# A change to a kernel

A Trainium2 kernel in raw Bass. Each change is traced through the code before it is run; then its result is given, and at the end why.

## The inputs

From the reference program:

~~~python
kernel_name = 'mk_decoder_postln_d1_seqx_r4_b80d73'
~~~

The reference program's inputs, by name, type and shape:

~~~text
x: float32 [2, 1024, 256]
ctx_1024: float32 [2, 64, 256]
mask_BxS2_ik0: int32 [2, 64]
L0_attn_qkv_w: float32 [768, 256]
L0_attn_qkv_b: float32 [768]
L0_attn_out_w: float32 [256, 256]
L0_attn_out_b: float32 [256]
L0_xattn_Wq: float32 [256, 256]
L0_xattn_Wk: float32 [256, 256]
L0_xattn_Wv: float32 [256, 256]
L0_xattn_Wo: float32 [256, 256]
L0_ffn_router_w: float32 [256, 16]
L0_ffn_router_b: float32 [16]
L0_ffn_w1: float32 [16, 256, 512]
L0_ffn_b1: float32 [16, 512]
L0_ffn_w2: float32 [16, 512, 256]
L0_ffn_b2: float32 [16, 256]
~~~

## The kernel

This version passes the check below. Parts that the changes do not touch are left out, as marked.

~~~python
from contextlib import ExitStack
import concourse.bass as bass
from concourse import mybir
from concourse.alu_op_type import AluOpType as ALU
F32 = mybir.dt.float32
F32R = mybir.dt.float32r
I32 = mybir.dt.int32
U32 = mybir.dt.uint32
ACT = mybir.ActivationFunctionType
AX = mybir.AxisListType
ds = bass.ds
P = 128
B, S, D = 2, 1024, 256
KD = D // P
NT = B * S // P
TPB = S // P
HEADS, DK, SK = 16, 16, 64
HPC = P // DK
PAIRS = HEADS // 2
VW = DK + 1
LG = PAIRS * 2 * VW
E, K, I = 16, 4, 512
KI = I // P
CAP = B * S
SLOT = 256
RW = D + 16
TOKENS = B * S
LEAST = (TOKENS * K) // SLOT
PAIRS_LEAST = LEAST // 2
PAIRS_MOST = (LEAST + E) // 2
NSTEP = 2 * PAIRS_MOST
SUM_BANKS = 5
EPS = 1e-5
NEG = -10000.0
HIDDEN = NEG * 4.0
POOL_SETUP = 23
TABLE_STEPS = 17
KEEP_OK, VO_OK, SETUP_DVE = 2, 13, 15
DRAIN = NT - 3
BIAS = 2
def done(t):
    return t + 1 + BIAS
def freed(t):
    return t + 1
def upto(t, ahead):
    return min(t + ahead, NT - 1) if isinstance(t, int) else t + ahead
def pipeline(eng, n, stages, drain=None):
    depth = max(skew for skew, _ in stages)
    first = depth + depth % 2 + 2
    pairs = (n - first) // 2
    def static(t):
        for skew, fn in stages:
            if 0 <= t - skew < n:
                fn(t - skew, (t - skew) % 2, (t - skew) // 2)
    for t in range(first):
        static(t)
    if pairs > 0:
        with eng.Fori(first // 2, first // 2 + pairs) as i:
            for q in range(2):
                for skew, fn in stages:
                    par = (q - skew) % 2
                    half = (q - skew - par) // 2
                    fn(i * 2 + (q - skew), par, i + half)
    start = first + 2 * max(pairs, 0)
    if drain:
        following = {fn: start - skew for skew, fn in stages}
        stages = drain
    for t in range(start, n + depth):
        if not drain:
            static(t)
            continue
        for skew, fn in stages:
            if following[fn] <= t - skew < n:
                fn(t - skew, (t - skew) % 2, (t - skew) // 2)
                following[fn] = t - skew + 1
def pipeline_upto(eng, more, stages):
    depth = max(skew for skew, _ in stages)
    first = depth + depth % 2 + 2
    for t in range(first):
        for skew, fn in stages:
            if t >= skew:
                fn(t - skew, (t - skew) % 2, (t - skew) // 2)
    with eng.Fori(first // 2, PAIRS_MOST) as i:
        with eng.If(i < more + PAIRS_LEAST):
            for q in range(2):
                for skew, fn in stages:
                    par = (q - skew) % 2
                    fn(i * 2 + (q - skew), par, i + (q - skew - par) // 2)
    for q in range(depth):
        for skew, fn in stages:
            if q < skew:
                par = (q - skew) % 2
                fn(more * 2 + (2 * PAIRS_LEAST + q - skew), par, more + (PAIRS_LEAST + (q - skew - par) // 2))
def decoder_layer(nc, x, ctx, mask, qkv_w, qkv_b, out_w, out_b, wq, wk, wv, wo,
                  router_w, router_b, w1, b1, w2, b2, out):
    xg_dram = nc.dram_tensor("expert_rows", [E * CAP + SLOT, RW], F32, kind="Internal").ap()
    sum_dram = nc.dram_tensor("expert_sum", [TOKENS + SLOT, D], F32, kind="Internal").ap()
# ... lines 98 to 101 left out
    with ExitStack() as stack:
        names = []
        def sem(name):
            return stack.enter_context(nc.semaphore(name))
        def count(name):
            s = sem(name)
            names.append(s)
            return s
        def sb(name, shape, dt=F32, where=stack):
            return where.enter_context(nc.sbuf_tensor(name, shape, dt))
        ps = stack.enter_context(nc.psum_tensor("ps", [P, 8, 512], F32))
# ... lines 113 to 138 left out
        def sbe(name, shape, dt=F32):
            return sb(name, shape, dt, early)
# ... lines 141 to 202 left out
        def sbs(name, shape, dt=F32):
            return sb(name, shape, dt, setup)
# ... lines 205 to 218 left out
        def sbl(name, shape, dt=F32):
            return sb(name, shape, dt, late)
# ... lines 221 to 269 left out
        cinv = count("cinv"); co = count("co"); cot = count("cot"); coc = count("coc")
        cy = count("cy"); cres = count("cres"); cbns = count("cbns"); cbna = count("cbna")
# ... lines 272 to 274 left out
        lif = count("lif"); loh = count("loh"); lmk = count("lmk"); lws = count("lws"); lwi = count("lwi")
        lw = count("lw"); pos_ps = count("pos_ps"); lpos = count("lpos"); lcar = count("lcar"); lohp = count("lohp"); lsl = count("lsl")
        lidx = count("lidx"); xdc = count("xdc"); x2k = count("x2k"); dest = count("dest")
        sc_dma = [[sem(f"sc_dma{p}{r}") for r in range(K)] for p in range(2)]
# ... lines 279 to 289 left out
        st_o = sem("st_o")
        def mm3(pe, o, ah, al, bh, bl, first, last):
            pe.matmul(o, ah, bh, start=first, stop=False)
            pe.matmul(o, ah, bl, start=False, stop=False)
            return pe.matmul(o, al, bh, start=False, stop=last)
# ... lines 295 to 297 left out
        def _(sp):
# ... lines 299 to 305 left out
            def load_x(t, p, k):
                sp.wait_ge(xT_ps, freed(t))
                sp.wait_ge(xres, freed(t))
                sp.dma_start(x_in[:, p], x_rows[ds(t * 2 * P, 2 * P), :].rearrange("(a p) d -> p a d", p=P)).then_inc(ld_x[p], 16)
            pipeline(sp, NT // 2, [(0, load_x)])
            sp.wait_ge(z_ok, 1)
            with sp.Fori(0, E * CAP // (4 * SLOT)) as i:
# ... lines 313 to 348 left out
        def _(pool):
# ... lines 350 to 379 left out
            pool.tensor_copy(zeros[:, :, D], spare_i[:]).then_inc(z_ok, 1)
            pool.memset(vb[:], 0.0).then_inc(mask_ok, 1)
            pool.wait_ge(c_dve, KEEP_OK)
            pool.tensor_scalar(hide[:], keep[0:1], -1.0, -HIDDEN, ALU.add, ALU.mult).then_inc(mask_ok, 1)
            pool.tensor_copy(ones_r[:], ones[:]).then_inc(mask_ok, 1)
            pool.tensor_copy(tri_r[:], tri[:]).then_inc(mask_ok, 1)
            pool.wait_ge(mask_ok, 4)
            for b in range(B):
                pool.tensor_copy(hide_r[:, b], hide[:, b].unsqueeze(1).broadcast_to([1, HPC, SK])).then_inc(mask_ok, 1)
            def residual(t, p, k):
                if isinstance(t, int) and t == 0:
                    pool.wait_ge(c_dve, VO_OK)
                pool.wait_ge(ld_x[p], 16 * k + 16)
                pool.tensor_tensor(x_all[:, ds(t * 2, 2), :], x_in[:, p], vo[:].unsqueeze(1).broadcast_to([P, 2, D]), ALU.add).then_inc(xres, 1)
            pipeline(pool, NT // 2, [(0, residual)])
            pool.wait_ge(c_dve, SETUP_DVE)
            kv = 0
            def kv_step(ins, kv):
                ins.then_inc(kv_ok, 1)
                pool.wait_ge(kv_ok, kv + 1)
                return kv + 1
            for b in range(B):
# ... lines 402 to 409 left out
            def root(t, p, k):
                pool.wait_ge(var, done(t))
                pool.tensor_tensor(rstd[:, p:p + 1], ve[:, p:p + 1], mhalf[:], ALU.pow).then_inc(rst, 1)
            def keep_x1(t, p, k):
                pool.wait_ge(x1, done(t))
                pool.tensor_copy(x_all[:, ds(t, 1), :], xs[:, ds(p, 1), :]).then_inc(x1k, 1)
            pipeline(pool, NT, [(0, root), (0, keep_x1)])
            def causal(t, p, k):
                if isinstance(t, int) and t < B:
                    pool.wait_ge(first_ok, t + 1)
                    pool.affine_select(prob[:, p].rearrange("p (h k) -> p h k", k=SK), prob[:, p].rearrange("p (h k) -> p h k", k=SK),
                                       [[0, HEADS], [-1, SK]], ALU.is_ge, HIDDEN, base=0, channel_multiplier=1).then_inc(causal_ok, 1)
            def root2(t, p, k):
                pool.wait_ge(cvar, done(t))
                pool.tensor_tensor(rstd[:, p:p + 1], ve[:, p:p + 1], mhalf[:], ALU.pow).then_inc(crst, 1)
            def dispatch(t, p, k):
                pool.wait_ge(lidx, done(t))
                pool.wait_ge(dest, done(t))
                pool.wait_ge(lw, done(t))
                pool.wait_ge(xdc, done(t))
                pool.sem_inc(passed, 1)
                for r in range(K):
                    pool.indirect_dma_start(
                        out=xg_dram, out_offset=bass.IndirectOffsetOnAxis(ap=idx[:, p, r:r + 1], axis=0),
                        in_=xd[:, p, r], in_offset=None).then_inc(sc_dma[p][r], 16)
            pool.wait_ge(ld_zero, 16 * (E * CAP // (4 * SLOT) + 2))
            pipeline(pool, NT, [(1, causal), (3, root2), (6, dispatch)],
                     drain=[(3, root2), (6, dispatch), (5, dispatch)])
            def split_w2(t, p, k):
                pool.wait_ge(w2h, done(t))
                pool.wait_ge(yps, freed(t))
                pool.tensor_tensor(w2_l[:, p], w2f[:, p], f(w2_h[:, p]), ALU.subtract).then_inc(w2l, 1)
            def results(t, p, k):
                pool.wait_ge(yok, done(t))
                pool.wait_ge(hmrow, done(t))
                if isinstance(t, int) and t == 0:
                    pool.wait_ge(ld_sum, 16 * (NT // 2))
                else:
                    for c in range(2):
                        pool.wait_ge(st_y[1 - p][c], 16 * k + 16 * p)
                pool.sem_inc(passed, 1)
                for c in range(2):
                    pool.indirect_dma_start(
                        out=sum_dram, out_offset=bass.IndirectOffsetOnAxis(ap=home_row[:, p, c:c + 1], axis=0),
                        in_=yb[:, p, c], in_offset=None, compute_op=ALU.add).then_inc(st_y[p][c], 16)
            pool.wait_ge(tb, 1)
            more = pool.value_load(more_pairs[0:1, 0:1], min_val=0, max_val=PAIRS_MOST - PAIRS_LEAST)
# ... lines 457 to 463 left out
        def _(pe):
            def turn(bank, w):
                for kc in range(KD):
                    for ko in range(KD):
                        mm = pe.transpose(ps[:, bank, kc * D + ko * P:kc * D + (ko + 1) * P],
                                          w[:, ko, kc * P:(kc + 1) * P], ident[:])
                mm.then_inc(c_pe, 1)
# ... lines 471 to 514 left out
            def turn_x(t, p, k):
                pe.wait_ge(ld_x[p], 16 * k + 16)
                pe.wait_ge(sTl, freed(t))
                for kc in range(KD):
                    for a in range(2):
                        mm = pe.transpose(ps[:, p, (kc * 2 + a) * P:(kc * 2 + a + 1) * P], x_in[:, p, a, kc * P:(kc + 1) * P], ident[:])
                mm.then_inc(xT_ps, 1)
            def values(t, p, k):
                pe.wait_ge(sTl, done(t))
                pe.wait_ge(sTh, done(t))
                pe.wait_ge(vl, freed(t))
                for a in range(2):
                    for kc in range(KD):
                        mm = mm3(pe, ps[:, 2 + p, a * D:(a + 1) * D], sT_h[:, p, kc, a], sT_l[:, p, kc, a],
                                 wvo_h[:, kc], wvo_l[:, kc], kc == 0, kc == KD - 1)
                mm.then_inc(v_ps, 1)
            pipeline(pe, NT // 2, [(0, turn_x), (1, values)])
            pe.wait_ge(vl, done(NT // 2 - 1))
            pe.wait_ge(vh, done(NT // 2 - 1))
            pe.wait_ge(xTl, done(NT // 2 - 1))
            def query(t, p, k):
                if p:
                    return
                pe.wait_ge(ql, freed(k) + 1)
                for jc in range(KD):
                    for ic in range(KD):
                        mm = mm3(pe, ps[:, 6, jc * 2 * P:(jc + 1) * 2 * P],
                                 a_h[:, ic, jc * P:(jc + 1) * P], a_l[:, ic, jc * P:(jc + 1) * P],
                                 xT_h[:, ic, ds(t * P, 2 * P)], xT_l[:, ic, ds(t * P, 2 * P)], ic == 0, ic == KD - 1)
                mm.then_inc(q_ps, 1)
            def scores(t, p, k):
                pe.wait_ge(ql, done(k))
                pe.wait_ge(qh, done(k))
                pe.wait_ge(ex, freed(t))
                b = t // TPB
                for jc in range(KD):
                    for kh in range(2):
                        mm = mm3(pe, ps[:, 2 * p + kh, :], q_h[:, jc, p], q_l[:, jc, p],
                                 xT_h[:, jc, ds(b * S + kh * 512, 512)], xT_l[:, jc, ds(b * S + kh * 512, 512)],
                                 jc == 0, jc == KD - 1)
                mm.then_inc(s_ps, 1)
            def turn_p(t, p, k):
                pe.wait_ge(ex, done(t))
                pe.wait_ge(ptl, freed(t) + 1)
                for kt in range(TPB):
                    mm = pe.transpose(ps[:, 4 + kt // 4, (kt % 4) * P:(kt % 4 + 1) * P],
                                      prob[:, p, kt * P:(kt + 1) * P], ident[:])
                mm.then_inc(tp, 1)
            def attend(t, p, k):
                pe.wait_ge(ptl, done(t))
                pe.wait_ge(pth, done(t))
                pe.wait_ge(x1c, freed(t) + 1)
                b = t // TPB
                for kt in range(TPB):
                    mm = mm3(pe, ps[:, 7, 0:D], pT_h[:, kt], pT_l[:, kt],
                             v_h[:, ds(b * TPB + kt, 1), :].rearrange("p a d -> p (a d)"),
                             v_l[:, ds(b * TPB + kt, 1), :].rearrange("p a d -> p (a d)"), kt == 0, kt == TPB - 1)
                mm.then_inc(o_ps, 1)
            def turn_x1(t, p, k):
                pe.wait_ge(x1, done(t))
                for kc in range(KD):
                    mm = pe.transpose(ps[:, 7, D + kc * P:D + (kc + 1) * P], xs[:, p, kc * P:(kc + 1) * P], ident[:])
                mm.then_inc(t1, 1)
            pipeline(pe, NT, [(2, turn_p), (1, scores), (3, turn_x1), (0, query), (2, attend)])
            pe.wait_ge(x1c, done(NT - 1))
            pe.wait_ge(kv_ok, B * (KD + 4))
            pe.wait_ge(mask_ok, 4 + B)
            def cquery(t, p, k):
                pe.wait_ge(cqc, freed(t) + 1)
                if not (isinstance(t, int) and t < 4):
                    pe.wait_ge(x2t, done(t - 4))
                for oc in range(KD):
                    for ic in range(KD):
                        mm = pe.matmul(ps[:, 4, oc * P:(oc + 1) * P], wqT[:, ic, oc * P:(oc + 1) * P],
                                       x1T[:, ic, ds(p * S + k * P, P)], start=ic == 0, stop=ic == KD - 1)
                mm.then_inc(cq_ps, 1)
            def cscores(t, p, k):
                pe.wait_ge(cqc, done(t))
                pe.wait_ge(csub, freed(t) + 1)
                for hc in range(KD):
                    pe.matmul(ps[:, hc], cq[:, p, hc], kb[:, p * KD + hc].rearrange("p h k -> p (h k)"), start=True, stop=False)
                    mm = pe.matmul(ps[:, hc], ones_r[0:1], hide_r[:, p].rearrange("p h k -> p (h k)"), start=False, stop=True)
                mm.then_inc(cs_ps, 1)
            def cturn_p(t, p, k):
                pe.wait_ge(cex, done(t))
                pe.wait_ge(cpc, freed(t) + 1)
                for g in range(PAIRS):
                    mm = pe.transpose(ps[:, 2 + g // 4, (g % 4) * P:(g % 4 + 1) * P],
                                      prob[:, p, g * P:(g + 1) * P], ident[:])
                mm.then_inc(ctp, 1)
            def cattend(t, p, k):
                pe.wait_ge(cpc, done(t))
                pe.wait_ge(co, freed(t) + 1)
                if not (isinstance(t, int) and t < 3):
                    pe.wait_ge(lgb, done(t - 3))
                for g in range(PAIRS):
                    mm = pe.matmul(ps[:, 5, g * 2 * VW:(g + 1) * 2 * VW], cpT[:, g], vb[:, p, g], start=True, stop=True)
                mm.then_inc(co_ps, 1)
            def turn_o(t, p, k):
                pe.wait_ge(co, done(t))
                pe.wait_ge(coc, freed(t) + 1)
                for kc in range(KD):
                    mm = pe.transpose(ps[:, 6, kc * P:(kc + 1) * P], octx[:, p, kc * P:(kc + 1) * P], ident[:])
                mm.then_inc(cot, 1)
            def project(t, p, k):
                pe.wait_ge(coc, done(t))
                pe.wait_ge(cres, freed(t) + 1)
                if not (isinstance(t, int) and t < 4):
                    before = 3 if isinstance(t, int) and t >= DRAIN else 4
                    pe.wait_ge(lcar, done(t - before))
                for kc in range(KD):
                    mm = pe.matmul(ps[:, 7, 0:D], oT[:, kc], woT[:, kc], start=kc == 0, stop=kc == KD - 1)
                mm.then_inc(cy, 1)
            def turn_x2(t, p, k):
                pe.wait_ge(x2, done(t))
                pe.wait_ge(x2t, freed(t) + 1)
                pe.wait_ge(cqc, done(upto(t, 3)))
                for kc in range(KD):
                    mm = pe.transpose(ps[:, 4, D + kc * P:D + (kc + 1) * P], xs[:, p, kc * P:(kc + 1) * P], ident[:])
                mm.then_inc(t2, 1)
            def logits(t, p, k):
                pe.wait_ge(x2t, done(t))
                pe.wait_ge(lgb, freed(t) + 1)
                pe.wait_ge(co, done(upto(t, 1)))
                for kc in range(KD):
                    mm = pe.matmul(ps[:, 5, LG:LG + E], x2T[:, p, kc], rw[:, kc], start=kc == 0, stop=kc == KD - 1)
                mm.then_inc(lg_ps, 1)
            def positions(t, p, k):
                pe.wait_ge(lmk, done(t))
                pe.wait_ge(lcar, freed(t) + 1)
                pe.wait_ge(cres, done(upto(t, 2)))
                pe.matmul(ps[:, 7, D:D + E], tri_r[:], mk[:, p], start=True, stop=True)
                pe.matmul(ps[:, 7, D + E:D + 2 * E], ones_r[:], mk[:, p], start=True, stop=True).then_inc(pos_ps, 1)
            pipeline(pe, NT, [(1, cscores), (3, turn_o), (4, turn_x2), (2, cturn_p), (6, positions), (3, project),
                              (0, cquery), (4, logits), (2, cattend)],
                     drain=[(6, positions), (1, cscores), (3, turn_o), (4, turn_x2), (2, cturn_p), (3, project),
                            (5, positions), (4, logits), (2, cattend)])
            pe.wait_ge(lcar, done(NT - 1))
            pe.wait_ge(csub, done(NT - 1))
            pe.wait_ge(cpc, done(NT - 1))
            pe.wait_ge(cqc, done(NT - 1))
            pe.wait_ge(lgb, done(NT - 1))
            pe.wait_ge(x2t, done(NT - 1))
            pe.wait_ge(ld_b2, 16)
            pe.wait_ge(lsh, done(NT - 1))
            for g in range(NT // 4):
                if g >= 2:
                    pe.wait_ge(sh_act, g - 1)
                for t in range(4 * g, 4 * g + 4):
# ... lines 664 to 677 left out
            def turn_g(t, p, k):
                pe.wait_ge(f_x[p], 16 * k + 16)
                pe.wait_ge(gtl, freed(t))
                for c in range(2):
                    for kc in range(KD):
                        mm = pe.transpose(ps[:, p, kc * SLOT + c * P:kc * SLOT + (c + 1) * P],
                                          xg[:, p, c, kc * P:(kc + 1) * P], ident[:])
                mm.then_inc(gt, 1)
# ... lines 686 to 696 left out
            def down(t, p, k):
                pe.wait_ge(hl, done(t))
                pe.wait_ge(hh, done(t))
                pe.wait_ge(w2l, done(t))
                pe.wait_ge(yok, freed(t))
                for c in range(2):
                    for j in range(KI):
                        mm = mm3(pe, ps[:, 6 + p, c * D:(c + 1) * D], h_h[:, p, j, c * P:(c + 1) * P],
                                 h_l[:, p, j, c * P:(c + 1) * P], w2_h[:, p, j], w2_l[:, p, j], j == 0, j == KI - 1)
                mm.then_inc(yps, 1)
# ... lines 707 to 709 left out
        def _(act):
# ... lines 711 to 728 left out
            def x_high(t, p, k):
                act.wait_ge(xT_ps, done(t))
                act.wait_ge(v_ps, freed(t))
                act.activation(sT_h[:, p].rearrange("p k a c -> p (k a c)"), ps[:, p], ACT.Copy).then_inc(sTh, 1)
                act.activation(xT_h[:, :, ds(t * 2 * P, 2 * P)], ps[:, p].rearrange("p (k c) -> p k c", k=KD), ACT.Copy).then_inc(xTh, 1)
            def v_high(t, p, k):
                act.wait_ge(v_ps, done(t))
                act.activation(v_h[:, ds(t * 2, 2), :].rearrange("p a d -> p (a d)"), ps[:, 2 + p], ACT.Copy).then_inc(vh, 1)
            pipeline(act, NT // 2, [(0, x_high), (1, v_high)])
            def q_high(t, p, k):
                if p:
                    return
                act.wait_ge(q_ps, done(k))
                act.wait_ge(s_ps, freed(t) + 1)
                for jc in range(KD):
                    ins = act.activation(q_h[:, jc].rearrange("p a c -> p (a c)"), ps[:, 6, jc * 2 * P:(jc + 1) * 2 * P], ACT.Identity,
                                         bias=u[:, jc:jc + 1])
                ins.then_inc(qh, 1)
            def p_high(t, p, k):
                act.wait_ge(tp, done(t))
                act.wait_ge(o_ps, freed(t) + 1)
                act.activation(pT_h[:].rearrange("p k c -> p (k c)"), ps[:, 4:6].rearrange("p b c -> p (b c)"),
                               ACT.Copy).then_inc(pth, 1)
            def exps(t, p, k):
                act.wait_ge(mxs, done(t))
                act.wait_ge(s_ps, done(t))
                act.wait_ge(tp, freed(t))
                act.wait_ge(ri, freed(t))
                act.activation(prob[:, p], ps[:, 2 * p:2 * p + 2].rearrange("p b c -> p (b c)"), ACT.Exp,
                               bias=nmaxs[:, p:p + 1], scale=1.0 / 16.0, accum_out=rsum[:, p:p + 1]).then_inc(ex, 1)
            def x1_turned(t, p, k):
                act.wait_ge(t1, done(t))
                act.activation(x1T[:, :, ds(t * P, P)], ps[:, 7, D:2 * D].rearrange("p (k c) -> p k c", c=P),
                               ACT.Copy).then_inc(x1c, 1)
            pipeline(act, NT, [(2, p_high), (3, x1_turned), (0, q_high), (1, exps)])
            def q_out(t, p, k):
                act.wait_ge(cq_ps, done(t))
                act.wait_ge(cs_ps, freed(t))
                act.activation(cq[:, p].rearrange("p k c -> p (k c)"), ps[:, 4, 0:D], ACT.Copy).then_inc(cqc, 1)
            def p_out(t, p, k):
                act.wait_ge(ctp, done(t))
                act.wait_ge(co_ps, freed(t) + 1)
                act.activation(cpT[:].rearrange("p k c -> p (k c)"), ps[:, 2:4].rearrange("p b c -> p (b c)"),
                               ACT.Copy).then_inc(cpc, 1)
            def o_out(t, p, k):
                act.wait_ge(cot, done(t))
                act.wait_ge(cy, freed(t) + 1)
                act.activation(oT[:].rearrange("p k c -> p (k c)"), ps[:, 6, 0:D], ACT.Copy).then_inc(coc, 1)
            def cexps(t, p, k):
                act.wait_ge(csub, done(t))
                act.activation(prob[:, p], prob[:, p], ACT.Exp, scale=0.25).then_inc(cex, 1)
            def x2_turned(t, p, k):
                act.wait_ge(t2, done(t))
                act.wait_ge(lg_ps, freed(t))
                act.activation(x2T[:, p].rearrange("p k c -> p (k c)"), ps[:, 4, D:2 * D], ACT.Copy).then_inc(x2t, 1)
            def keep_x2(t, p, k):
                act.wait_ge(x2, done(t))
                act.activation(x_all[:, ds(p * TPB + k, 1), :], xs[:, ds(p, 1), :], ACT.Copy).then_inc(x2k, 1)
            def pack(t, p, k):
                act.wait_ge(x2k, done(t))
                if not (isinstance(t, int) and t < 2):
                    for r in range(K):
                        act.wait_ge(sc_dma[p][r], 16 * k)
                act.sem_inc(passed, 1)
                act.activation(xd[:, p, :, 0:D], x_all[:, ds(p * TPB + k, 1), :].broadcast_to([P, K, D]), ACT.Copy).then_inc(xdc, 1)
            def rexps(t, p, k):
                act.wait_ge(lmx, done(t))
                act.activation(lexp[:, p], lg[:, p], ACT.Exp, bias=lmax[:, p:p + 1], accum_out=lsum[:, p:p + 1]).then_inc(lex, 1)
            pipeline(act, NT, [(3, o_out), (4, x2_turned), (2, p_out), (1, cexps), (0, q_out), (5, pack), (4, keep_x2), (4, rexps)],
                     drain=[(3, o_out), (4, x2_turned), (2, p_out), (1, cexps), (5, pack), (4, keep_x2), (4, rexps)])
            for g in range(NT // 4):
                act.wait_ge(sh_pe, g + 1)
                act.activation(shT[:, 4 * g:4 * g + 4].rearrange("e t c -> e (t c)"), ps[0:E, g % 2], ACT.Copy).then_inc(sh_act, 1)
            for m in range(NT // 2):
                act.wait_ge(xb, m + 1)
                act.dma_start(sum_dram[m * 2 * P:(m + 1) * 2 * P, :].rearrange("(a p) d -> p a d", p=P), x_all[:, 2 * m:2 * m + 2]).then_inc(ld_sum, 16)
            def y_out(t, p, k):
                act.wait_ge(yps, done(t))
                act.wait_ge(hmon, done(t))
                if not (isinstance(t, int) and t < 2):
                    for c in range(2):
                        act.wait_ge(st_y[p][c], 16 * k)
                act.sem_inc(passed, 1)
                for c in range(2):
                    ins = act.activation(yb[:, p, c], ps[:, 6 + p, c * D:(c + 1) * D], ACT.Copy, scale=home_on[:, p, c, 1:2])
                ins.then_inc(yok, 1)
            def g_high(t, p, k):
                act.wait_ge(gt, done(t))
                act.wait_ge(hps, freed(t))
                act.activation(gT_h[:, p].rearrange("p k c -> p (k c)"), ps[:, p], ACT.Copy).then_inc(gth, 1)
            def gelus(t, p, k):
                act.wait_ge(hps, done(t))
                act.wait_ge(f_b1[p], 16 * k + 16)
                act.wait_ge(hl, freed(t))
                act.wait_ge(hh, freed(t))
                for j in range(KI):
                    ins = act.activation(hf[:, p, j], ps[:, 2 + 2 * p + j // 2, (j % 2) * SLOT:(j % 2 + 1) * SLOT],
                                         ACT.Gelu, bias=b1f[:, p, j:j + 1])
                ins.then_inc(gel, 1)
            def h_high(t, p, k):
                act.wait_ge(gel, done(t))
                act.wait_ge(yps, freed(t))
                act.activation(h_h[:, p], hf[:, p], ACT.Copy).then_inc(hh, 1)
# ... lines 832 to 840 left out
        def _(dve):
            n = [0]
            def step(ins):
                n[0] += 1
                ins.then_inc(c_dve, 1)
            def low(o, src, hi):
                step(dve.tensor_tensor(o, src, f(hi), ALU.subtract))
# ... lines 848 to 850 left out
            dve.wait_ge(ld_c, 16 * 9)
            step(dve.tensor_scalar(keep[:], mask_i[:], 0.0, None, ALU.not_equal))
            assert n[0] == KEEP_OK, n[0]
            dve.wait_ge(c_act, 1)
# ... lines 855 to 877 left out
            def x_low(t, p, k):
                dve.wait_ge(xTh, done(t))
                dve.wait_ge(v_ps, freed(t))
                dve.tensor_tensor(sT_l[:, p].rearrange("p k a c -> p (k a c)"), ps[:, p], f(sT_h[:, p].rearrange("p k a c -> p (k a c)")),
                                  ALU.subtract).then_inc(sTl, 1)
                dve.wait_ge(sTl, done(t))
                dve.tensor_copy(xT_l[:, :, ds(t * 2 * P, 2 * P)], f(sT_l[:, p].rearrange("p k a c -> p k (a c)"))).then_inc(xTl, 1)
            def v_low(t, p, k):
                dve.wait_ge(vh, done(t))
                dve.tensor_tensor(v_l[:, ds(t * 2, 2), :].rearrange("p a d -> p (a d)"), ps[:, 2 + p],
                                  f(v_h[:, ds(t * 2, 2), :].rearrange("p a d -> p (a d)")), ALU.subtract).then_inc(vl, 1)
            pipeline(dve, NT // 2, [(0, x_low), (1, v_low)])
            def norm(t, p, src, dst, s_in, s_bn, s_ag, s_var, s_rst, s_out):
                dve.wait_ge(s_in, done(t))
                dve.bn_stats(bn[:, p], src).then_inc(s_bn, 1)
                dve.wait_ge(s_bn, done(t))
                dve.sem_inc(passed, 1)
                dve.bn_aggr(mv[:, p], bn[:, p]).then_inc(s_ag, 1)
                dve.wait_ge(s_ag, done(t))
                dve.tensor_scalar(ve[:, p:p + 1], mv[:, p, 1:2], EPS, None, ALU.add).then_inc(s_var, 1)
                dve.wait_ge(s_rst, done(t))
                dve.tensor_scalar(dst, src, mv[:, p, 0:1], rstd[:, p:p + 1], ALU.subtract, ALU.mult).then_inc(s_out, 1)
            dve.wait_ge(xres, done(NT // 2 - 1))
            def row_max(t, p, k):
                dve.wait_ge(s_ps, done(t))
                dve.wait_ge(ex, freed(t))
                dve.tensor_reduce(nmax[:, p:p + 1], ps[:, 2 * p:2 * p + 2].rearrange("p b c -> p (b c)"), AX.X, ALU.max).then_inc(mx, 1)
                dve.wait_ge(mx, done(t))
                dve.tensor_scalar(nmaxs[:, p:p + 1], nmax[:, p:p + 1], -1.0 / 16.0, None, ALU.mult).then_inc(mxs, 1)
            def q_low(t, p, k):
                if p:
                    return
                dve.wait_ge(qh, done(k))
                dve.wait_ge(s_ps, freed(t) + 1)
                for jc in range(KD):
                    ins = dve.scalar_tensor_tensor(q_l[:, jc].rearrange("p a c -> p (a c)"), ps[:, 6, jc * 2 * P:(jc + 1) * 2 * P], u[:, jc:jc + 1],
                                                   f(q_h[:, jc].rearrange("p a c -> p (a c)")), ALU.add, ALU.subtract)
                ins.then_inc(ql, 1)
            def p_low(t, p, k):
                dve.wait_ge(pth, done(t))
                dve.wait_ge(o_ps, freed(t) + 1)
                dve.tensor_tensor(pT_l[:].rearrange(flat), ps[:, 4:6].rearrange("p b c -> p (b c)"), f(pT_h[:].rearrange(flat)),
                                  ALU.subtract).then_inc(ptl, 1)
            def finish(t, p, k):
                dve.wait_ge(ex, done(t))
                dve.reciprocal(rinv[:, p:p + 1], rsum[:, p:p + 1]).then_inc(ri, 1)
                dve.wait_ge(ri, done(t))
                dve.wait_ge(o_ps, done(t))
                dve.scalar_tensor_tensor(yres[:, p], ps[:, 7, 0:D], rinv[:, p:p + 1],
                                         x_all[:, ds(t, 1), :].rearrange("p a d -> p (a d)"), ALU.mult, ALU.add).then_inc(res, 1)
                dve.wait_ge(t1, freed(t))
                dve.wait_ge(x1k, freed(t))
                norm(t, p, yres[:, p], xs[:, p], res, bns, bna, var, rst, x1)
            pipeline(dve, NT, [(3, finish), (2, p_low), (1, row_max), (0, q_low)])
            heads = "p (h k) -> p h k"
            def scored(t, p):
                if isinstance(t, int) and t < B:
                    return prob[:, p].rearrange(heads, k=SK)
                return ps[:, 0:2].rearrange("p b (h k) -> p (b h) k", k=SK)
            def head_max(t, p, k):
                dve.wait_ge(cs_ps, done(t))
                if isinstance(t, int) and t < B:
                    dve.tensor_copy(prob[:, p], ps[:, 0:2].rearrange("p b c -> p (b c)")).then_inc(first_ok, 1)
                    dve.wait_ge(causal_ok, t + 1)
                dve.tensor_reduce(hmax[:, p], scored(t, p), AX.X, ALU.max).then_inc(cmx, 1)
            def sub_max(t, p, k):
                dve.wait_ge(cmx, done(t))
                dve.wait_ge(ctp, freed(t))
                dve.tensor_tensor(prob[:, p].rearrange(heads, k=SK), scored(t, p),
                                  hmax[:, p].unsqueeze(2).broadcast_to([P, HEADS, SK]), ALU.subtract).then_inc(csub, 1)
            pv = ps[:, 5, 0:PAIRS * 2 * VW].rearrange("p (h c) -> p h c", c=VW)
            def head_inv(t, p, k):
                dve.wait_ge(co_ps, done(t))
                dve.reciprocal(hinv[:, p].unsqueeze(2), pv[:, :, DK:VW]).then_inc(cinv, 1)
            def head_norm(t, p, k):
                dve.wait_ge(cinv, done(t))
                dve.wait_ge(cot, freed(t))
                dve.tensor_tensor(octx[:, p].rearrange("p (h d) -> p h d", d=DK), pv[:, :, 0:DK],
                                  hinv[:, p].unsqueeze(2).broadcast_to([P, HEADS, DK]), ALU.mult).then_inc(co, 1)
            def residual2(t, p, k):
                dve.wait_ge(cy, done(t))
                dve.tensor_tensor(yres[:, p], ps[:, 7, 0:D],
                                  x_all[:, ds(p * TPB + k, 1), :].rearrange("p a d -> p (a d)"), ALU.add).then_inc(cres, 1)
            def stats2(t, p, k):
                dve.wait_ge(cres, done(t))
                dve.bn_stats(bn[:, p], yres[:, p]).then_inc(cbns, 1)
            def aggr2(t, p, k):
                dve.wait_ge(cbns, done(t))
                dve.sem_inc(passed, 1)
                dve.bn_aggr(mv[:, p], bn[:, p]).then_inc(cbna, 1)
            def var2(t, p, k):
                dve.wait_ge(cbna, done(t))
                dve.tensor_scalar(ve[:, p:p + 1], mv[:, p, 1:2], EPS, None, ALU.add).then_inc(cvar, 1)
            def norm2(t, p, k):
                dve.wait_ge(crst, done(t))
                dve.wait_ge(t2, freed(t))
                dve.wait_ge(x2k, freed(t))
                dve.tensor_scalar(xs[:, p], yres[:, p], mv[:, p, 0:1], rstd[:, p:p + 1], ALU.subtract, ALU.mult).then_inc(x2, 1)
            def logits_out(t, p, k):
                dve.wait_ge(lg_ps, done(t))
                dve.wait_ge(co_ps, done(upto(t, 2)))
                dve.tensor_tensor(lg[:, p], ps[:, 5, LG:LG + E], rb[:], ALU.add).then_inc(lgb, 1)
            def logits_max(t, p, k):
                dve.wait_ge(lgb, done(t))
                dve.tensor_reduce(lmax[:, p:p + 1], lg[:, p], AX.X, ALU.max, negate=True).then_inc(lmx, 1)
            def router_inv(t, p, k):
                dve.wait_ge(lex, done(t))
                dve.reciprocal(linv[:, p:p + 1], lsum[:, p:p + 1]).then_inc(lin, 1)
            def router_probs(t, p, k):
                dve.wait_ge(lin, done(t))
                dve.tensor_scalar(rp[:, p], lexp[:, p], linv[:, p:p + 1], None, ALU.mult).then_inc(lpr, 1)
            def largest(t, p, k):
                dve.wait_ge(lpr, done(t))
                dve.sem_inc(passed, 1)
                dve.max(mx8[:, p], rp[:, p]).then_inc(l8, 1)
            def chosen(t, p, k):
                dve.wait_ge(l8, done(t))
                dve.sem_inc(passed, 1)
                dve.max_index(ix8[:, p], mx8[:, p], rp[:, p]).then_inc(li8, 1)
                dve.tensor_reduce(wsum[:, p:p + 1], mx8[:, p, 0:K], AX.X, ALU.add).then_inc(lws, 1)
            def chosen_float(t, p, k):
                dve.wait_ge(li8, done(t))
                dve.tensor_copy(ixf[:, p], ix8[:, p, 0:K]).then_inc(lif, 1)
                dve.wait_ge(lws, done(t))
                dve.reciprocal(winv[:, p:p + 1], wsum[:, p:p + 1]).then_inc(lwi, 1)
            def one_hot(t, p, k):
                dve.wait_ge(lif, done(t))
                dve.tensor_tensor(oh[:, p], iota16[:].unsqueeze(1).broadcast_to([P, K, E]),
                                  ixf[:, p].unsqueeze(2).broadcast_to([P, K, E]), ALU.is_equal).then_inc(loh, 1)
            def chosen_mask(t, p, k):
                dve.wait_ge(loh, done(t))
                dve.wait_ge(pos_ps, freed(t))
                with nc.allow_low_precision(reason="a sum of zeros and at most a one is exact"):
                    dve.tensor_reduce(mk[:, p], oh[:, p].rearrange("p r e -> p e r"), AX.X, ALU.add).then_inc(lmk, 1)
            def all_shares(t, p, k):
                dve.wait_ge(lmk, done(t))
                dve.scalar_tensor_tensor(shares[:, ds(p * TPB + k, 1), :].rearrange("p a e -> p (a e)"), rp[:, p], winv[:, p:p + 1],
                                         f(mk[:, p]), ALU.mult, ALU.mult).then_inc(lsh, 1)
            def rows_of(t, p, k):
                dve.wait_ge(pos_ps, done(t))
                ahead = 2 if isinstance(t, int) and t >= DRAIN - 3 else 3
                dve.wait_ge(cy, done(upto(t, ahead)))
                dve.wait_ge(lcar, freed(t) + 1)
                dve.tensor_tensor(pos[:, p], ps[:, 7, D:D + E], carry[:], ALU.add).then_inc(lpos, 1)
            def next_rows(t, p, k):
                dve.wait_ge(pos_ps, done(t))
                dve.tensor_tensor(carry[:], ps[:, 7, D + E:D + 2 * E], carry[:], ALU.add).then_inc(lcar, 1)
            def pick_rows(t, p, k):
                dve.wait_ge(lpos, done(t))
                dve.tensor_tensor(ohp[:, p], oh[:, p], pos[:, p].unsqueeze(1).broadcast_to([P, K, E]), ALU.mult).then_inc(lohp, 1)
            def slots(t, p, k):
                dve.wait_ge(lohp, done(t))
                dve.tensor_reduce(slotf[:, p], ohp[:, p], AX.X, ALU.add).then_inc(lsl, 1)
            def indices(t, p, k):
                dve.wait_ge(lsl, done(t))
                for r in range(K):
                    if not (isinstance(t, int) and t < 2):
                        dve.wait_ge(sc_dma[p][r], 16 * k)
                dve.tensor_copy(idx[:, p], slotf[:, p]).then_inc(lidx, 1)
                dve.tensor_scalar(xd[:, p, :, D], xd[:, p, :, D], float(P), None, ALU.add).then_inc(dest, 1)
                dve.wait_ge(lwi, done(t))
                dve.tensor_scalar(xd[:, p, :, D + 1], mx8[:, p, 0:K], winv[:, p:p + 1], None, ALU.mult).then_inc(lw, 1)
            pipeline(dve, NT, [(5, router_inv), (1, head_max), (5, router_probs), (1, sub_max), (5, largest), (3, residual2),
                               (5, chosen), (3, stats2), (5, chosen_float), (6, rows_of), (3, aggr2), (6, next_rows), (5, one_hot),
                               (3, var2), (6, pick_rows), (5, chosen_mask), (6, slots), (5, all_shares), (6, indices),
                               (3, norm2), (2, head_inv), (2, head_norm), (4, logits_out), (4, logits_max)],
                     drain=[(6, rows_of), (6, next_rows), (6, pick_rows), (6, slots), (6, indices), (1, head_max), (1, sub_max),
                            (5, router_inv), (5, router_probs), (5, largest), (5, chosen), (5, chosen_float), (5, one_hot),
                            (5, chosen_mask), (5, all_shares), (3, residual2), (3, stats2), (3, aggr2), (3, var2),
                            (5, rows_of), (5, next_rows), (5, pick_rows), (5, slots), (5, indices),
                            (2, head_inv), (2, head_norm), (3, norm2), (4, logits_out), (4, logits_max)])
            m = [0]
            def tstep(ins):
                m[0] += 1
                ins.then_inc(tb_dve, 1)
                dve.wait_ge(tb_dve, m[0])
            NB = CAP // SLOT
            dve.wait_ge(lcar, done(NT - 1))
            tstep(dve.scalar_tensor_tensor(cnt[:], iota16[:], -float(CAP), carry[:], ALU.mult, ALU.add))
            tstep(dve.tensor_tensor(cmp8[:], cnt[:].unsqueeze(2).broadcast_to([P, E, NB]),
                                    thr[:].unsqueeze(1).broadcast_to([P, E, NB]), ALU.is_gt))
            tstep(dve.tensor_reduce(ntile[:], cmp8[:], AX.X, ALU.add))
            tstep(dve.tensor_tensor(cmpe[:], trie[:], ntile[:].unsqueeze(1).broadcast_to([P, E, E]), ALU.mult))
            tstep(dve.tensor_reduce(ends[:], cmpe[:], AX.X, ALU.add))
            tstep(dve.tensor_scalar(past[:], ends[0:NSTEP], sid[:], None, ALU.is_le))
            tstep(dve.tensor_reduce(es[:], past[:], AX.X, ALU.add))
            tstep(dve.tensor_tensor(past2[:], past[:], ntile[0:NSTEP], ALU.mult))
            tstep(dve.tensor_reduce(st[:], past2[:], AX.X, ALU.add))
            tstep(dve.tensor_tensor(row[:], sid[:], st[:], ALU.subtract))
            tstep(dve.tensor_scalar(row[:], row[:], float(SLOT), None, ALU.mult))
            tstep(dve.scalar_tensor_tensor(row[:], es[:], float(CAP), row[:], ALU.mult, ALU.add))
            tstep(dve.tensor_scalar(tabf[:, 0:1], row[:], float(E * CAP), None, ALU.min))
            tstep(dve.tensor_scalar(tabf[:, 1:2], es[:], float(E - 1), None, ALU.min))
            tstep(dve.tensor_scalar(begun[:], even[:], ends[:, E - 1:E], None, ALU.is_lt))
            tstep(dve.tensor_reduce(npf[:], begun[:], AX.X, ALU.add))
            tstep(dve.tensor_scalar(more_pairs[:], npf[0:1], -float(PAIRS_LEAST), None, ALU.add))
            assert m[0] == TABLE_STEPS, m[0]
            dve.wait_ge(tb_ps, 1)
# ... lines 1076 to 1082 left out
            def split_w1(t, p, k):
                dve.wait_ge(f_w1[p], 16 * k + 16)
                dve.wait_ge(hps, freed(t))
                dve.tensor_copy(w1_h[:, p], w1f[:, p]).then_inc(w1h, 1)
                dve.wait_ge(w1h, done(t))
                dve.tensor_tensor(w1_l[:, p], w1f[:, p], f(w1_h[:, p]), ALU.subtract).then_inc(w1l, 1)
            def w2_high(t, p, k):
                dve.wait_ge(f_w2[p], 16 * k + 16)
                dve.wait_ge(yps, freed(t))
                dve.tensor_copy(w2_h[:, p], w2f[:, p]).then_inc(w2h, 1)
            def home_in(t, p, k):
                dve.wait_ge(f_x[p], 16 * k + 16)
                dve.wait_ge(hmon, freed(t))
                dve.tensor_copy(home[:, p], xg[:, p, :, D:D + 2]).then_inc(hm, 1)
            def home_further(t, p, k):
                dve.wait_ge(hm, done(t))
                dve.wait_ge(hmrow, freed(t))
                dve.wait_ge(yok, freed(t))
                dve.tensor_copy(home_on[:, p], home[:, p]).then_inc(hmon, 1)
            def g_low(t, p, k):
                dve.wait_ge(gth, done(t))
                dve.wait_ge(hps, freed(t))
                dve.tensor_tensor(gT_l[:, p].rearrange(flat), ps[:, p], f(gT_h[:, p].rearrange(flat)), ALU.subtract).then_inc(gtl, 1)
            def h_low(t, p, k):
                dve.wait_ge(hh, done(t))
                dve.wait_ge(yps, freed(t))
                dve.tensor_tensor(h_l[:, p], hf[:, p], f(h_h[:, p]), ALU.subtract).then_inc(hl, 1)
            def home_rows(t, p, k):
                dve.wait_ge(hmon, done(t))
                if not (isinstance(t, int) and t < 2):
                    for c in range(2):
                        dve.wait_ge(st_y[p][c], 16 * k)
                dve.tensor_copy(home_row[:, p], home_on[:, p, :, 0]).then_inc(hmrow, 1)
# ... lines 1116 to 1118 left out
            def shifts(m):
                dve.wait_ge(erst, m + 1)
                if m >= 2:
                    dve.wait_ge(eo, 2 * m - 2)
                dve.scalar_tensor_tensor(shift[:, m % 2], tmv[:, m % 2, :, 0], -1.0, trstd[:, m % 2], ALU.mult, ALU.mult).then_inc(shift_ok, 1)
            for m in range(NT // 2):
# ... lines 1125 to 1135 left out
                if m >= 2:
                    dve.wait_ge(erst, m - 1)
                dve.tensor_scalar(tve[:, m % 2], tmv[:, m % 2, :, 1], EPS, None, ALU.add).then_inc(evar, 1)
            shifts(NT // 2 - 1)
_INS = ['x', 'ctx_1024', 'mask_BxS2_ik0', 'L0_attn_qkv_w', 'L0_attn_qkv_b', 'L0_attn_out_w', 'L0_attn_out_b',
        'L0_xattn_Wq', 'L0_xattn_Wk', 'L0_xattn_Wv', 'L0_xattn_Wo', 'L0_ffn_router_w', 'L0_ffn_router_b',
        'L0_ffn_w1', 'L0_ffn_b1', 'L0_ffn_w2', 'L0_ffn_b2']
def kernel(**inputs):
# ... lines 1144 to 1148 left out
    for name in _INS:
        a = np.ascontiguousarray(inputs[name])
        arrays[f"in_{name}"] = a
        args.append(nc.dram_tensor(f"in_{name}", a.shape, mybir.dt.from_np(a.dtype), kind="ExternalInput").ap())
    args.append(nc.dram_tensor("out", (B, S, D), F32, kind="ExternalOutput").ap())
# ... lines 1154 to 1157 left out
~~~

## The check

Each version is built for the chip and then run in the instruction-level simulator with its race detector on. The run must end, and the outputs must be finite and agree with the reference within bounds. A version can fail by a data race, a semaphore race, a deadlock, NaN or inf, wrong values, a read of memory that it has not written, or a refusal by the build. The simulator fills memory that was never written with NaN and refuses most reads of bytes that still belong to an earlier tile. The race detector takes semaphore waits and drains, with what follows from them, as order. Queue order serves between TensorE's matmuls and transposes, except in the row-tile case below; on another engine it does not order a compute instruction's write after an earlier compute instruction's read, whatever the distance. It also counts as data races, when nothing orders them, two engines on one PSUM bank and 32-partition quadrant, reads included; two matmuls from different row tiles of one tiling mode into one bank and quadrant; and two Pool instructions in which different Q7 cores both read or both write the same 16 partitions, the cores being counted from each operand's start partition. A wait on an engine's compute instruction covers its earlier compute instructions. Most reads of SBUF or PSUM bytes last written under another tensor's name are refused, padding included.

## Change 1, to the kernel above

~~~diff
--- before.py
+++ after.py
@@ -36,7 +36,7 @@
 POOL_SETUP = 23
 TABLE_STEPS = 17
 KEEP_OK, VO_OK, SETUP_DVE = 2, 13, 15
-DRAIN = NT - 3
+RAMP = 3
 BIAS = 2
 def done(t):
     return t + 1 + BIAS
@@ -44,12 +44,12 @@
     return t + 1
 def upto(t, ahead):
     return min(t + ahead, NT - 1) if isinstance(t, int) else t + ahead
-def pipeline(eng, n, stages, drain=None):
+def pipeline(eng, n, stages, ramp=None, ramp_steps=0):
     depth = max(skew for skew, _ in stages)
     first = depth + depth % 2 + 2
     pairs = (n - first) // 2
     def static(t):
-        for skew, fn in stages:
+        for skew, fn in ramp if t < ramp_steps else stages:
             if 0 <= t - skew < n:
                 fn(t - skew, (t - skew) % 2, (t - skew) // 2)
     for t in range(first):
@@ -61,18 +61,8 @@
                     par = (q - skew) % 2
                     half = (q - skew - par) // 2
                     fn(i * 2 + (q - skew), par, i + half)
-    start = first + 2 * max(pairs, 0)
-    if drain:
-        following = {fn: start - skew for skew, fn in stages}
-        stages = drain
-    for t in range(start, n + depth):
-        if not drain:
-            static(t)
-            continue
-        for skew, fn in stages:
-            if following[fn] <= t - skew < n:
-                fn(t - skew, (t - skew) % 2, (t - skew) // 2)
-                following[fn] = t - skew + 1
+    for t in range(first + 2 * max(pairs, 0), n + depth):
+        static(t)
 def pipeline_upto(eng, more, stages):
     depth = max(skew for skew, _ in stages)
     first = depth + depth % 2 + 2
@@ -433,8 +423,7 @@
                         out=xg_dram, out_offset=bass.IndirectOffsetOnAxis(ap=idx[:, p, r:r + 1], axis=0),
                         in_=xd[:, p, r], in_offset=None).then_inc(sc_dma[p][r], 16)
             pool.wait_ge(ld_zero, 16 * (E * CAP // (4 * SLOT) + 2))
-            pipeline(pool, NT, [(1, causal), (3, root2), (6, dispatch)],
-                     drain=[(3, root2), (6, dispatch), (5, dispatch)])
+            pipeline(pool, NT, [(1, causal), (3, root2), (6, dispatch)])
             def split_w2(t, p, k):
                 pool.wait_ge(w2h, done(t))
                 pool.wait_ge(yps, freed(t))
@@ -575,11 +564,10 @@
                 for kc in range(KD):
                     mm = pe.transpose(ps[:, 7, D + kc * P:D + (kc + 1) * P], xs[:, p, kc * P:(kc + 1) * P], ident[:])
                 mm.then_inc(t1, 1)
-            pipeline(pe, NT, [(2, turn_p), (1, scores), (3, turn_x1), (0, query), (2, attend)])
-            pe.wait_ge(x1c, done(NT - 1))
-            pe.wait_ge(kv_ok, B * (KD + 4))
-            pe.wait_ge(mask_ok, 4 + B)
             def cquery(t, p, k):
+                if not (isinstance(t, int) and t == 0):
+                    cquery_of(t, p, k)
+            def cquery_of(t, p, k):
                 pe.wait_ge(cqc, freed(t) + 1)
                 if not (isinstance(t, int) and t < 4):
                     pe.wait_ge(x2t, done(t - 4))
@@ -589,8 +577,14 @@
                                        x1T[:, ic, ds(p * S + k * P, P)], start=ic == 0, stop=ic == KD - 1)
                 mm.then_inc(cq_ps, 1)
             def cscores(t, p, k):
+                if not (isinstance(t, int) and t == 0):
+                    cscores_of(t, p, k)
+            def cscores_of(t, p, k):
                 pe.wait_ge(cqc, done(t))
-                pe.wait_ge(csub, freed(t) + 1)
+                if isinstance(t, int) and 0 < t <= B:
+                    pe.wait_ge(first_ok, t)
+                else:
+                    pe.wait_ge(csub, freed(t) + 1)
                 for hc in range(KD):
                     pe.matmul(ps[:, hc], cq[:, p, hc], kb[:, p * KD + hc].rearrange("p h k -> p (h k)"), start=True, stop=False)
                     mm = pe.matmul(ps[:, hc], ones_r[0:1], hide_r[:, p].rearrange("p h k -> p (h k)"), start=False, stop=True)
@@ -620,8 +614,7 @@
                 pe.wait_ge(coc, done(t))
                 pe.wait_ge(cres, freed(t) + 1)
                 if not (isinstance(t, int) and t < 4):
-                    before = 3 if isinstance(t, int) and t >= DRAIN else 4
-                    pe.wait_ge(lcar, done(t - before))
+                    pe.wait_ge(lcar, done(t - 4))
                 for kc in range(KD):
                     mm = pe.matmul(ps[:, 7, 0:D], oT[:, kc], woT[:, kc], start=kc == 0, stop=kc == KD - 1)
                 mm.then_inc(cy, 1)
@@ -645,10 +638,17 @@
                 pe.wait_ge(cres, done(upto(t, 2)))
                 pe.matmul(ps[:, 7, D:D + E], tri_r[:], mk[:, p], start=True, stop=True)
                 pe.matmul(ps[:, 7, D + E:D + 2 * E], ones_r[:], mk[:, p], start=True, stop=True).then_inc(pos_ps, 1)
+            def last_turn_x1(t, p, k):
+                if isinstance(t, int) and t == NT - 1:
+                    pe.wait_ge(kv_ok, B * (KD + 4))
+                    pe.wait_ge(mask_ok, 4 + B)
+                    cquery_of(0, 0, 0)
+                    cscores_of(0, 0, 0)
+                turn_x1(t, p, k)
+            pipeline(pe, NT, [(2, turn_p), (1, scores), (3, last_turn_x1), (0, query), (2, attend)])
+            pe.wait_ge(x1c, done(NT - 1))
             pipeline(pe, NT, [(1, cscores), (3, turn_o), (4, turn_x2), (2, cturn_p), (6, positions), (3, project),
-                              (0, cquery), (4, logits), (2, cattend)],
-                     drain=[(6, positions), (1, cscores), (3, turn_o), (4, turn_x2), (2, cturn_p), (3, project),
-                            (5, positions), (4, logits), (2, cattend)])
+                              (0, cquery), (4, logits), (2, cattend)])
             pe.wait_ge(lcar, done(NT - 1))
             pe.wait_ge(csub, done(NT - 1))
             pe.wait_ge(cpc, done(NT - 1))
@@ -760,11 +760,18 @@
                 act.wait_ge(t1, done(t))
                 act.activation(x1T[:, :, ds(t * P, P)], ps[:, 7, D:2 * D].rearrange("p (k c) -> p k c", c=P),
                                ACT.Copy).then_inc(x1c, 1)
-            pipeline(act, NT, [(2, p_high), (3, x1_turned), (0, q_high), (1, exps)])
             def q_out(t, p, k):
+                if not (isinstance(t, int) and t == 0):
+                    q_copy(t, p, k)
+            def q_copy(t, p, k):
                 act.wait_ge(cq_ps, done(t))
                 act.wait_ge(cs_ps, freed(t))
                 act.activation(cq[:, p].rearrange("p k c -> p (k c)"), ps[:, 4, 0:D], ACT.Copy).then_inc(cqc, 1)
+            def last_x1_turned(t, p, k):
+                if isinstance(t, int) and t == NT - 1:
+                    q_copy(0, 0, 0)
+                x1_turned(t, p, k)
+            pipeline(act, NT, [(2, p_high), (3, last_x1_turned), (0, q_high), (1, exps)])
             def p_out(t, p, k):
                 act.wait_ge(ctp, done(t))
                 act.wait_ge(co_ps, freed(t) + 1)
@@ -795,7 +802,7 @@
                 act.wait_ge(lmx, done(t))
                 act.activation(lexp[:, p], lg[:, p], ACT.Exp, bias=lmax[:, p:p + 1], accum_out=lsum[:, p:p + 1]).then_inc(lex, 1)
             pipeline(act, NT, [(3, o_out), (4, x2_turned), (2, p_out), (1, cexps), (0, q_out), (5, pack), (4, keep_x2), (4, rexps)],
-                     drain=[(3, o_out), (4, x2_turned), (2, p_out), (1, cexps), (5, pack), (4, keep_x2), (4, rexps)])
+                     ramp=[(3, o_out), (4, x2_turned), (2, p_out), (0, q_out), (1, cexps), (5, pack), (4, keep_x2), (4, rexps)], ramp_steps=RAMP)
             for g in range(NT // 4):
                 act.wait_ge(sh_pe, g + 1)
                 act.activation(shT[:, 4 * g:4 * g + 4].rearrange("e t c -> e (t c)"), ps[0:E, g % 2], ACT.Copy).then_inc(sh_act, 1)
@@ -1015,8 +1022,7 @@
                                          f(mk[:, p]), ALU.mult, ALU.mult).then_inc(lsh, 1)
             def rows_of(t, p, k):
                 dve.wait_ge(pos_ps, done(t))
-                ahead = 2 if isinstance(t, int) and t >= DRAIN - 3 else 3
-                dve.wait_ge(cy, done(upto(t, ahead)))
+                dve.wait_ge(cy, done(upto(t, 3)))
                 dve.wait_ge(lcar, freed(t) + 1)
                 dve.tensor_tensor(pos[:, p], ps[:, 7, D:D + E], carry[:], ALU.add).then_inc(lpos, 1)
             def next_rows(t, p, k):
@@ -1040,12 +1046,7 @@
             pipeline(dve, NT, [(5, router_inv), (1, head_max), (5, router_probs), (1, sub_max), (5, largest), (3, residual2),
                                (5, chosen), (3, stats2), (5, chosen_float), (6, rows_of), (3, aggr2), (6, next_rows), (5, one_hot),
                                (3, var2), (6, pick_rows), (5, chosen_mask), (6, slots), (5, all_shares), (6, indices),
-                               (3, norm2), (2, head_inv), (2, head_norm), (4, logits_out), (4, logits_max)],
-                     drain=[(6, rows_of), (6, next_rows), (6, pick_rows), (6, slots), (6, indices), (1, head_max), (1, sub_max),
-                            (5, router_inv), (5, router_probs), (5, largest), (5, chosen), (5, chosen_float), (5, one_hot),
-                            (5, chosen_mask), (5, all_shares), (3, residual2), (3, stats2), (3, aggr2), (3, var2),
-                            (5, rows_of), (5, next_rows), (5, pick_rows), (5, slots), (5, indices),
-                            (2, head_inv), (2, head_norm), (3, norm2), (4, logits_out), (4, logits_max)])
+                               (3, norm2), (2, head_inv), (2, head_norm), (4, logits_out), (4, logits_max)])
             m = [0]
             def tstep(ins):
                 m[0] += 1
~~~

### Trace

1. The hunks in order.
 - `DRAIN` goes and `RAMP = 3` comes in.
 - `pipeline` loses the drain table and gains `ramp`/`ramp_steps`; the tail becomes `static(t)`.
 - Pool: the drain list for causal/root2/dispatch goes.
 - PE: cquery(0) and cscores(0) move into `last_turn_x1` at t = 15 (banks 4, 0, 1; semaphores cqc, cq_ps, cs_ps). The kv_ok and mask_ok waits move with them.
 - PE: cscores(1) and cscores(2) wait on `first_ok` in place of `csub`.
 - PE: project always waits lcar done(t-4); the drain list goes.
 - ACT: q_copy(0) (bank 4, `cq[:, 0]`) moves into `last_x1_turned`; steps 0..2 use the ramp order.
 - DVE: `rows_of` always waits cy three ahead; the drain list goes.

2. Numbers. NT = 16, and done(t) = t+3. freed(t) = t+1 means item t-2 is done, and freed(t)+1 means item t-1 is done. The PE self-attention pipeline has depth 3, so first = 6 and pairs = 5. The loop covers steps 6..15, and 16..18 are static. Item 15 of the skew-3 stage falls at step 18 with an integer t, so `t == NT - 1` is met once. In the loop t is no int and the plain function runs. ACT has the same depth and also reaches the branch at step 18.

3. Is `cquery_of(0, 0, 0)` run before its inputs exist? It reads `x1T[:, ic, ds(0, P)]`. attend(15) at PE step 17 waits `x1c, freed(15) + 1` = 17 = done(14), so x1_turned(0) has completed. The later x1_turned(15) writes columns from 15*P, which are disjoint. wqT comes from setup, whose lines are left out. The waits `kv_ok, B * (KD + 4)` and `mask_ok, 4 + B` still stand in front, so kb, hide_r and ones_r are covered. The dropped predecessor is `x1c, done(NT - 1)`, which tile 0 does not need; it now stands after the pipeline, before the other queries.

4. Bank 4 under the early query: the previous user is turn_p(15), read by p_high(15) on ACT and p_low(15) on DVE. attend(15) waited `ptl, done(15)` and `pth, done(15)`, so both reads are finished. No bank conflict there.

5. Banks 0 and 1 under cscores(0): `csub >= 2` is met by the bias alone, so another wait has to protect them. Their last writer is scores(14) (p = 0, banks 0 and 1). Readers are row_max(14) and exps(14). turn_p(14) waited `ex, done(14)`, and exps(14) itself waited `mxs, done(14)`, which follows row_max. Both readers are ordered before PE step 18. exps(15) used banks 2 and 3.

6. Can the insertion deadlock? PE step 18: cquery(0) raises cq_ps to 3, and cscores(0) waits `cqc, done(0)`. ACT step 18: p_high(15) was issued at step 17, then q_copy(0) waits cq_ps 3 and cs_ps 1 (bias) and increments cqc. cscores(0) proceeds, then turn_x1(15) waits `x1, done(15)`. DVE's finish(15) needs o_ps(15), t1 done(13) and rst from Pool, none of which needs cscores. ACT's x1_turned(15) then waits t1. Pool's kv work precedes its root pipeline in program order. No cycle.

7. Bank 7: finish(15) may be reading columns 0:D while PE works on banks 4, 0 and 1. turn_x1(15) writes bank 7 only after x1, which follows that read.

8. Are the calls duplicated or lost? The wrappers `cquery` and `cscores` skip integer t = 0, and `q_out` skips it too; ACT and PE agree. Each of cq_ps, cqc and cs_ps receives exactly 16 increments, so later counts hold.

9. The `first_ok` waits. first_ok is read by Pool as `t + 1` without bias, after the increment on head_max(t)'s copy. cscores(1) waits 1: the copy of banks 0 and 1 into `prob[:, 0]` is done. For t < B, `scored` returns prob, so the reduce and sub_max never read PSUM again. cscores(2) waits 2: copy(1) done, with the same property. cscores(3) waits csub 5 = done(2), and sub_max(2) is the last PSUM reader of item 2. Dropping csub therefore exposes no reader. `cq[:, p]` reuse is held by `cs_ps, freed(t)` in q_copy.

10. The prob overwrite at head_max(0) follows `cs_ps, done(0)`. PE raised it after turn_p(14) and turn_p(15), and a wait on an engine's compute instruction covers its earlier compute instructions. Safe for both halves.

11. The ramp on ACT.
 - Step 1: q_out(1), cexps(0). cquery(1) waits cqc done(0), already met.
 - Step 2: p_out(0), q_out(2), cexps(1). PE step 2 runs cscores(1) (needs cqc done(1), first_ok 1), cturn_p(0) (needs cex(0), from ACT step 1), cquery(2), cattend(0). q_out(2) needs cquery(2), which does not need cex(1).
 - Step 3, normal order: o_out(0), p_out(1), cexps(2), q_out(3). PE step 3 has cscores(2) first, needing cqc done(2) and first_ok 2. DVE's head_max(1) also needs `causal_ok` 2, from Pool step 2.
 No cycle.

12. The tail without drain: depth 6, loop steps 8..15, static steps 16..21. At step s PE issues positions(s-6), then project(s-3), which waits lcar done(s-7). DVE's rows_of(s-6) waits cy done(s-3) from that step; residual2(s-3) stands before it. At s = 18, rows_of(12) waits cy done(15) and project(15) waits lcar done(11): satisfiable. At s = 19, positions(13) waits cres done(15) through `upto`, raised at step 18; rows_of(13) waits cy done(15). At s = 21, item 15 follows lcar done(14).

13. Bank 7 conflicts in that tail: rows_of and next_rows read only after cy of the last project issued. The next PE write to the bank, positions(s-5), waits `lcar, freed(t) + 1`, after next_rows(s-6). Closed.

14. Banks 4 and 5 in the tail. turn_x2(12) waits cqc done(15) by the clamp. logits(s-4) waits co done(s-3), and logits_out waits co_ps done(s-2), clamped to 15 at s = 18 and 19. cattend(s-2) waits lgb done(s-5). No DVE read meets a PE write.

15. Remaining names: every visible use of `DRAIN` and `drain=` is removed. Dispatch stays at skew 6 after indices, and sc_dma counts are unchanged. Where `cq` lies in SBUF is in left-out lines; by step 18 only DVE's finish(15) and Pool's root(15)/keep_x1(15) are still open, and their tensors remain in use afterwards.

16. Forecast: no fault follows from the printed lines. The riskiest new access is cscores(1) overwriting banks 0 and 1 before sub_max(0). It is closed by `return prob[:, p].rearrange(heads, k=SK)` together with the first_ok wait. Small residual risk lies in the left-out allocation of cq. A pass is expected.

Verdict before the run: it passes the check (chance of passing: 90 in 100).

### Result

The version passed the check.

## Why change 1 passed

A near version failed with a data race:

~~~text
PsumBankConflict: PSUM bank conflict (core 0): DVE READ(ps) and the earlier PE WRITE(ps) both use PSUM bank 5, partitions 0-31, and nothing orders them: the earlier instruction is PE instruction #1502 and engine DVE is only synchronized with PE instructions through #1500.
Prior Instruction I-2530 :  PE Matmult out=[dt.float32@ps_set+2832:[[4096, 128], [1, 16]]] in=[dt.float32@rw_set+16:[[32, 128], [1, 16]], dt.float32@x2T_set+128:[[512, 128], [1, 128]]] start_tensor_calc=False stop_tensor_calc=True tile_size=(128, 128) tile_position=(0, 0)  update:S[lg_ps]++1
[cut]
~~~

From that version to this one (the hunks that bear on the fault; 10 others are left out):

~~~diff
--- before.py
+++ after.py
@@ -62,16 +62,6 @@
                     half = (q - skew - par) // 2
                     fn(i * 2 + (q - skew), par, i + half)
-    start = first + 2 * max(pairs, 0)
-    if drain:
-        following = {fn: start - skew for skew, fn in stages}
-        stages = drain
-    for t in range(start, n + depth):
-        if not drain:
-            static(t)
-            continue
-        for skew, fn in stages:
-            if following[fn] <= t - skew < n:
-                fn(t - skew, (t - skew) % 2, (t - skew) // 2)
-                following[fn] = t - skew + 1
+    for t in range(first + 2 * max(pairs, 0), n + depth):
+        static(t)
 def pipeline_upto(eng, more, stages):
     depth = max(skew for skew, _ in stages)
@@ -646,8 +639,15 @@
                 pe.matmul(ps[:, 7, D:D + E], tri_r[:], mk[:, p], start=True, stop=True)
                 pe.matmul(ps[:, 7, D + E:D + 2 * E], ones_r[:], mk[:, p], start=True, stop=True).then_inc(pos_ps, 1)
+            def last_turn_x1(t, p, k):
+                if isinstance(t, int) and t == NT - 1:
+                    pe.wait_ge(kv_ok, B * (KD + 4))
+                    pe.wait_ge(mask_ok, 4 + B)
+                    cquery_of(0, 0, 0)
+                    cscores_of(0, 0, 0)
+                turn_x1(t, p, k)
+            pipeline(pe, NT, [(2, turn_p), (1, scores), (3, last_turn_x1), (0, query), (2, attend)])
+            pe.wait_ge(x1c, done(NT - 1))
             pipeline(pe, NT, [(1, cscores), (3, turn_o), (4, turn_x2), (2, cturn_p), (6, positions), (3, project),
-                              (0, cquery), (4, logits), (2, cattend)],
-                     drain=[(6, positions), (1, cscores), (3, turn_o), (4, turn_x2), (2, cturn_p), (3, project),
-                            (2, cattend), (4, logits), (5, positions)])
+                              (0, cquery), (4, logits), (2, cattend)])
             pe.wait_ge(lcar, done(NT - 1))
             pe.wait_ge(csub, done(NT - 1))
~~~

The near version broke at PSUM bank 5, which holds both the `cattend` output and the `logits` columns at `LG`. `head_inv(t)` reads that bank after `dve.wait_ge(co_ps, done(t))`, and `head_norm(t)` after waits on `cinv` and on `cot` of two items earlier. They name no `lg_ps`.

What protects them is PE order in the stage list, `(0, cquery), (4, logits), (2, cattend)`. `logits(s-4)` is issued before `cattend(s-2)`, and by the check's rule a wait on an engine's compute instruction covers its earlier compute instructions. The tail now calls `static(t)` with this same list, and the old kernel's drain list also kept logits first.

The near version's drain had `(2, cattend), (4, logits), (5, positions)`. Of the head reads, its `logits` waits only for `co` of `upto(t, 1)`, which is s-3, so `head_norm(s-2)` need not be done. The message matches: DVE is synchronized through #1500, likely the last `cattend` matmul, and the writer #1502 updates `lg_ps`, being the second of the two `logits` matmuls. The x2T offset 128 gives p = 0 and kc = 1. The likely pair is `logits(12)` against `head_inv(14)` or `head_norm(14)` at s = 16, the first drain step.

The PSUM page makes a same bank and quadrant overlap of two engines a hardware error, reads included.

The trace in hindsight. The forecast was right. Step 14 comes nearest the deciding place but closes it with "No DVE read meets a PE write" without naming that `logits` precedes `cattend` on PE.

Three false details. Step 14, "waits cqc done(15) by the clamp": 12 + 3 is 15 exactly; the clamp first acts at t = 13. Step 15, "only DVE's finish(15) and Pool's root(15)/keep_x1(15) are still open": `keep_x1(14)` may be open too, since finish(15) waits `x1k` only for item 13 and the `x1c` wait does not cover it. Step 15, "their tensors remain in use afterwards": finish(15) also uses `rsum` and `rinv`, which no later printed stage uses.

Steps 3, 6 and 15 lean on left-out lines. The pass settles, for the simulator only, the doubt over the allocation of `cq`.

To carry over. When a change replaces or reorders pipeline stage lists, check for each PSUM bank shared by two stages that the write a reader does not wait for is issued before the matmul whose semaphore it does wait on, or itself waits until that reader is done.
